# Ordering of the per-sample tap table between the dynamic-weight stage and the result stage on VectorE, in the three-stage software pipeline of the two-block convolution kernel

A Trainium2 kernel in raw Bass, reviewed for correctness before it was run.

## The reference

~~~python
import numpy as np
import jax
import jax.numpy as jnp
def _softmax(x, axis=-1):
    return jax.nn.softmax(x, axis=axis)
def _gelu(x):
    return jax.nn.gelu(x, approximate=True)
def _silu(x):
    return jax.nn.silu(x)
def _sigmoid(x):
    return jax.nn.sigmoid(x)
def _layernorm(x, axis=-1, eps=1e-5):
    m = jnp.mean(x, axis=axis, keepdims=True)
    v = jnp.var(x, axis=axis, keepdims=True)
    return (x - m) / jnp.sqrt(v + eps)
def _scatter_add(tgt, idx, src, axis=0):
    return tgt.at[idx].add(src)
def _segment_sum(src, seg, n):
    return jax.ops.segment_sum(src, seg, n)
kernel_name = 'mk_conv_preact_d2_conv_nchw96_a0aab5'
def setup_inputs(seed: int = 0):
    np.random.seed(seed)
    _w = jnp.asarray
    def _rec_inputs():
        import jax
        import jax.numpy as jnp
        _gk = jax.random.key(seed)
        x = -4.65e-05 + 0.9999 * jax.random.normal(jax.random.fold_in(_gk, 1), (8, 96, 256, 256), jnp.float32)
        return x
    x = _rec_inputs()
    def _L0_conv_setup():
        import jax, jax.numpy as jnp
        import numpy as np
        DIM = 96
        HEADS = 6
        EPS = 1e-12
        def _conv(x, w, padding, groups=1):
            return jax.lax.conv_general_dilated(x, w, window_strides=(1, 1), padding=padding, dimension_numbers=('NCHW', 'OIHW', 'NCHW'), feature_group_count=groups)
        key = jax.random.key(seed)
        k0, k1, k2, k3 = jax.random.split(key, 4)
        B, C, H, W = (8, DIM, 256, 256)
        x = jax.random.normal(k0, (B, C, H, W), dtype=jnp.float32)
        qkv_w = jax.random.normal(k1, (3 * C, C, 1, 1), dtype=jnp.float32) * 0.05
        qkv_dw_w = jax.random.normal(k2, (3 * C, 1, 3, 3), dtype=jnp.float32) * 0.05
        proj_w = jax.random.normal(k3, (C, C, 1, 1), dtype=jnp.float32) * 0.05
        return {'x': x, 'qkv_w': qkv_w, 'qkv_dw_w': qkv_dw_w, 'proj_w': proj_w}
    _L0_conv_all = _L0_conv_setup()
    _L0_conv_in = {k: v for k, v in _L0_conv_all.items() if k in ('qkv_w', 'qkv_dw_w', 'proj_w', )}
    del _L0_conv_all
    def _L1_conv_setup():
        import jax, jax.numpy as jnp
        import numpy as np
        DIM = 96
        K = 3
        STRIDE = 1
        PAD = 1
        RED = 4
        BN_EPS = 1e-05
        def _dynamic_weight(x, w1, gamma, beta, running_mean, running_var, w2, b2):
            pooled = jnp.mean(x, axis=(2, 3))
            h1 = pooled @ w1.T
            h1 = (h1 - running_mean) * jax.lax.rsqrt(running_var + BN_EPS) * gamma + beta
            h1 = jax.nn.sigmoid(h1)
            wdyn = h1 @ w2.T + b2
            return wdyn.reshape(x.shape[0], DIM, K, K)
        def _per_sample_depthwise(x, weight, bias):
            def one(xi, wi):
                out = jax.lax.conv_general_dilated(xi[None], wi[:, None], window_strides=(STRIDE, STRIDE), padding=[(PAD, PAD), (PAD, PAD)], dimension_numbers=('NCHW', 'OIHW', 'NCHW'), feature_group_count=DIM)
                return out[0]
            y = jax.vmap(one)(x, weight)
            return y + bias[None, :, None, None]
        key = jax.random.key(seed)
        ks = jax.random.split(key, 8)
        b, c, h, w = (32, DIM, 128, 128)
        cr = DIM // RED
        return {'x': jax.random.normal(ks[0], (b, c, h, w), jnp.float32), 'w1': jax.random.normal(ks[1], (cr, c), jnp.float32) * 0.1, 'gamma': jnp.ones((cr,), jnp.float32), 'beta': jnp.zeros((cr,), jnp.float32), 'running_mean': jax.random.normal(ks[2], (cr,), jnp.float32) * 0.1, 'running_var': jax.random.uniform(ks[3], (cr,), jnp.float32, 0.5, 1.5), 'w2': jax.random.normal(ks[4], (DIM * K * K, cr), jnp.float32) * 0.1, 'b2': jax.random.normal(ks[5], (DIM * K * K,), jnp.float32) * 0.1, 'bias': jnp.zeros((DIM,), jnp.float32)}
    _L1_conv_all = _L1_conv_setup()
    _L1_conv_in = {k: v for k, v in _L1_conv_all.items() if k in ('w1', 'gamma', 'beta', 'running_mean', 'running_var', 'w2', 'b2', 'bias', )}
    del _L1_conv_all
    return {
        "x": x,
        "L0_conv_qkv_w": _L0_conv_in["qkv_w"],
        "L0_conv_qkv_dw_w": _L0_conv_in["qkv_dw_w"],
        "L0_conv_proj_w": _L0_conv_in["proj_w"],
        "L1_conv_w1": _L1_conv_in["w1"],
        "L1_conv_gamma": _L1_conv_in["gamma"],
        "L1_conv_beta": _L1_conv_in["beta"],
        "L1_conv_running_mean": _L1_conv_in["running_mean"],
        "L1_conv_running_var": _L1_conv_in["running_var"],
        "L1_conv_w2": _L1_conv_in["w2"],
        "L1_conv_b2": _L1_conv_in["b2"],
        "L1_conv_bias": _L1_conv_in["bias"],
    }
def reference(x, L0_conv_qkv_w, L0_conv_qkv_dw_w, L0_conv_proj_w, L1_conv_w1, L1_conv_gamma, L1_conv_beta, L1_conv_running_mean, L1_conv_running_var, L1_conv_w2, L1_conv_b2, L1_conv_bias):
    import jax
    import jax.numpy as jnp
    def _L0_conv_ref(x, qkv_w, qkv_dw_w, proj_w):
        import jax, jax.numpy as jnp
        import numpy as np
        DIM = 96
        HEADS = 6
        EPS = 1e-12
        def _conv(x, w, padding, groups=1):
            return jax.lax.conv_general_dilated(x, w, window_strides=(1, 1), padding=padding, dimension_numbers=('NCHW', 'OIHW', 'NCHW'), feature_group_count=groups)
        B, C, H, W = x.shape
        heads = HEADS
        hd = C // heads
        scale = hd ** (-0.5)
        qkv = _conv(x, qkv_w, 'VALID')
        qkv = _conv(qkv, qkv_dw_w, 'SAME', groups=3 * C)
        q, k, v = jnp.split(qkv, 3, axis=1)
        def rs(t):
            return t.reshape(B, heads, hd, H * W)
        q, k, v = (rs(q), rs(k), rs(v))
        q = q / jnp.maximum(jnp.linalg.norm(q, axis=-1, keepdims=True), EPS)
        k = k / jnp.maximum(jnp.linalg.norm(k, axis=-1, keepdims=True), EPS)
        attn = jnp.einsum('bhcn,bhdn->bhcd', q, k) * scale
        attn = jax.nn.softmax(attn, axis=-1)
        out = jnp.einsum('bhcd,bhdn->bhcn', attn, v).reshape(B, C, H, W)
        return _conv(out, proj_w, 'VALID')
    def _L1_conv_ref(x, w1, gamma, beta, running_mean, running_var, w2, b2, bias):
        import jax, jax.numpy as jnp
        import numpy as np
        DIM = 96
        K = 3
        STRIDE = 1
        PAD = 1
        RED = 4
        BN_EPS = 1e-05
        def _dynamic_weight(x, w1, gamma, beta, running_mean, running_var, w2, b2):
            pooled = jnp.mean(x, axis=(2, 3))
            h1 = pooled @ w1.T
            h1 = (h1 - running_mean) * jax.lax.rsqrt(running_var + BN_EPS) * gamma + beta
            h1 = jax.nn.sigmoid(h1)
            wdyn = h1 @ w2.T + b2
            return wdyn.reshape(x.shape[0], DIM, K, K)
        def _per_sample_depthwise(x, weight, bias):
            def one(xi, wi):
                out = jax.lax.conv_general_dilated(xi[None], wi[:, None], window_strides=(STRIDE, STRIDE), padding=[(PAD, PAD), (PAD, PAD)], dimension_numbers=('NCHW', 'OIHW', 'NCHW'), feature_group_count=DIM)
                return out[0]
            y = jax.vmap(one)(x, weight)
            return y + bias[None, :, None, None]
        weight = _dynamic_weight(x, w1, gamma, beta, running_mean, running_var, w2, b2)
        return _per_sample_depthwise(x, weight, bias)
    def _gn(v, G=32, eps=1e-5):
        B_, C_, H_, W_ = v.shape
        g = v.reshape(B_, G, C_ // G, H_, W_)
        m = jnp.mean(g, axis=(2, 3, 4), keepdims=True)
        s = jnp.var(g, axis=(2, 3, 4), keepdims=True)
        return ((g - m) / jnp.sqrt(s + eps)).reshape(v.shape)
    def _ln_c(v, eps=1e-6):
        m = jnp.mean(v, axis=1, keepdims=True)
        s = jnp.var(v, axis=1, keepdims=True)
        return (v - m) / jnp.sqrt(s + eps)
    def _ln_t(v, eps=1e-5):
        m = jnp.mean(v, axis=-1, keepdims=True)
        s = jnp.var(v, axis=-1, keepdims=True)
        return (v - m) / jnp.sqrt(s + eps)
    def _to_tokens(v):
        B_, C_, H_, W_ = v.shape
        return v.reshape(B_, C_, H_ * W_).transpose(0, 2, 1)
    def _from_tokens(t, like):
        B_, C_, H_, W_ = like.shape
        return t.transpose(0, 2, 1).reshape(B_, C_, H_, W_)
    x = x + _L0_conv_ref(_gn(x), L0_conv_qkv_w, L0_conv_qkv_dw_w, L0_conv_proj_w)
    x = x + _L1_conv_ref(_gn(x), L1_conv_w1, L1_conv_gamma, L1_conv_beta, L1_conv_running_mean, L1_conv_running_var, L1_conv_w2, L1_conv_b2, L1_conv_bias)
    return x
_drawn_inputs = setup_inputs
def setup_inputs(seed=0):
    import zlib
    import numpy as np
    out = dict(_drawn_inputs(seed))
    spreads = {'L1_conv_gamma': (1.0, 0.6), 'L1_conv_beta': (0.0, 0.515), 'L1_conv_bias': (0.0, 0.1)}
    factors = {'L0_conv_qkv_w': 6.448,
     'L0_conv_qkv_dw_w': 6.269,
     'L0_conv_proj_w': 6.134,
     'L1_conv_w1': 200.0,
     'L1_conv_running_var': 200.0,
     'L1_conv_running_mean': 23.289}
    for name, (base, spread) in spreads.items():
        noise = np.random.default_rng([zlib.crc32(name.encode()), seed]).standard_normal(out[name].shape)
        drawn = base * np.exp(spread * noise) if base else spread * noise
        out[name] = jnp.asarray(drawn.astype(out[name].dtype))
    for name, factor in factors.items():
        out[name] = (out[name] * factor).astype(out[name].dtype)
    return out
~~~

## The kernel before

This version failed with a data race:

~~~text
RaceCondition: Single-core race (core 0)
READ(par_all) without proper synchronization with prior op WRITE(par_all) which is DVE instruction #5730, but this READ is only synchronized with DVE instructions through #5729.
Prior Instruction I-7429 : DVE TensorTensor wait:S[dve_dyn]>=127 out=[dt.float32@par_all_set+11:[[312, 128], [13, 24], [1, 2]]] in=[dt.float32@par_all_set+9:[[312, 128], [13, 24], [0, 2]], dt.float32@constants_set+472:[[730, 128], [0, 24], [1, 2]]] op=AluOpType.mult  update:S[dve_dyn]++1
Current Instruction I-7445 : DVE TensorScalarPtr out=[dt.float32@par_set:[[39, 128], [1, 39]]] in=[dt.float32@par_all_set:R[DVE_tmp_7450][[312, 128], [1, 39]], 1] op0=AluOpType.mult reverse0=False op1=AluOpType.bypass reverse1=False apply_transpose=False is_tensor_scalar_addr=False is_scalar_tensor_tensor=False is_tensor_tensor_scan=False negate_second_output=False  update:S[par_taken]++1
~~~

Parts that the change does not touch are left out, as marked.

~~~python
from contextlib import ExitStack
import numpy as np
import concourse.bass as bass
from concourse import mybir
B, C, H, W = 8, 96, 256, 256
HEADS = 6
HD = C // HEADS
GN_GROUPS = 32
CPG = C // GN_GROUPS
RED = 24
K1 = C + 1
K2 = K1 + 1
QK = 2 * C
GN_EPS = 1e-5
BN_EPS = 1e-5
NORM_EPS = 1e-12
TAPS = 9
WP = W + 4
WB = W + 2
U = 8
UK = 4
NK = H // (U * UK)
RK = U * UK
NU = H // U
RING = 16
LAG = 6
LAGS = [(0, dy) for dy in range(3)] + [(dx, dy) for dx in (1, 2) for dy in range(-2, 3)]
NL = len(LAGS)
LAG_W = 5 * K2
V_TAPS = (1, 2, 3, 5, 6, 7, 8)
Y_TAPS = tuple(range(1, TAPS))
CG = 4
BL = 128 // CG
NG = C // CG
GK = NG // NK
NV = TAPS + 2
NP = NV + 2
PAIRS = H // 2
UP = U // 2
EDGES = [(i, n) for i in range(2) for n in range(3)] + [(i, n) for i in (2, 3) for n in range(2)]
EP = (W + 2) // 3
UNIT_OPS = "vvvyvvyvvyyyy"
assert UNIT_OPS.count("v") == len(V_TAPS) and UNIT_OPS.count("y") * UK == GK * len(Y_TAPS)
COLS = {}
# ... lines 45 to 49 left out
NCONST = _at
# ... lines 51 to 65 left out
PE_ATT = (["means0", "folded", "folded_vT", "folded_v"] + [f"lag_w{j}" for j in range(7)]
          + [f"lag_qk{d}" for d in range(NL)] + [f"ring{j}" for j in range(10)]
          + ["ring_qk", "dots_t", "logits", "attn_proj", "middle"])
DVE_ATT = (["lags0", "squares0", "sums0", "sumsq0", "mean0", "meansq0", "var0", "vareps0", "rstd0", "fold_diag0",
# ... lines 70 to 73 left out
ACT_ATT = (["lags1", "lags2", "std0", "folded_vT", "folded_v"] + [f"lag_w{j}" for j in range(7)]
           + [f"ring{j}" for j in range(10)] + ["norm", "exp"])
PE_DYN = ["means1", "hidden", "dynamic", "spread"]
DVE_DYN = ["sums1", "mean1", "meansq1", "var1", "vareps1", "rstd1", "channel1", "pooled", "dyn_b2", "taps1",
           "taps1_res", "col_mean", "col_bias", "columns", "taps_spread", "edge_means"]
ACT_DYN = ["std1", "gate"]
def at(steps, name):
    return steps.index(name) + 1
def build(nc, x, qkv_wT, dw_t, lag_t, dw_rep, dw_v, proj_wT, w1T, bn, w2T, b2, bias, const, ends, out):
    f32 = mybir.dt.float32
    f32r = mybir.dt.float32r
    ALU = mybir.AluOpType
    ACT = mybir.ActivationFunctionType
    AX = mybir.AxisListType.X
    x1_dram = nc.dram_tensor("x1", [B, C * H + 2, W], f32, kind="Internal").ap()
    coef_dram = nc.dram_tensor("coef", [C, NL, 2 * QK], f32, kind="Internal").ap()
    N_PA, N_DA, N_AA = len(PE_ATT), len(DVE_ATT), len(ACT_ATT)
    N_PD, N_DD, N_AD = len(PE_DYN), len(DVE_DYN), len(ACT_DYN)
    with ExitStack() as ctx:
        def sb(name, shape, dt=f32):
            return ctx.enter_context(nc.sbuf_tensor(name, shape, dt))
        def sem(name):
            return ctx.enter_context(nc.semaphore(name))
# ... lines 97 to 162 left out
        def ps(name):
            return ctx.enter_context(nc.psum_tensor(name, [128, 512], f32))
# ... lines 165 to 187 left out
        pe_att, dve_att, act_att = sem("pe_att"), sem("dve_att"), sem("act_att")
        pe_dyn, dve_dyn, act_dyn = sem("pe_dyn"), sem("dve_dyn"), sem("act_dyn")
        pads_zeroed = sem("pads_zeroed")
        xs_loaded = [sem(f"xs_loaded_{j}") for j in range(GK)]
# ... lines 192 to 196 left out
        SETUP_DMAS = 12
        NVT, NYT = len(V_TAPS), len(Y_TAPS)
        VP = PAIRS + 1
# ... lines 200 to 317 left out
        def _(pe):
# ... lines 319 to 331 left out
            def step(s, lags_, conv):
# ... lines 333 to 380 left out
                        o = x1_bank[p % 2][0:C, :]
                        nc.tensor.matmul(o, mid_w[:, :], xp[c % 2][:, 2 * p:2 * p + 2, :], start=True, stop=False)
                        if p == 0:
                            pe.wait_ge(v_tap, (b * NU + unit + 1) * NVT)
                        nc.tensor.matmul(o, out_w[:, :], v_sum[:, 2 * p:2 * p + 2, :], start=False,
                                         stop=True).then_inc(x1_ready, 1)
                def turn(k, first=False):
                    for c in range(UK):
                        if conv:
                            v_pairs(c, k)
                        if lags_:
                            for r in range(c * U, (c + 1) * U):
                                turn_row(k, r, first)
                                if not first:
                                    pe.wait_ge(row_lo, a * H + k * RK + r - LAG + 3)
                                    lag_row(r + RING - LAG, -2, 2)
                                elif r >= LAG:
                                    pe.wait_ge(row_lo, a * H + r - LAG + 3)
                                    lag_row(r - LAG, -min(r - LAG, 2), 2)
                        if conv:
                            x1_pairs(c, k)
                if lags_:
                    if conv:
                        pe.wait_ge(dve_att, a * N_DA)
                    for dx in range(3):
                        n = (3 if dx == 0 else 5) * K2
                        nc.tensor.matmul(acc[dx][0:K1, 0:n], const_("zero", 128)[:, 0:K1], ct[:, 0:n],
                                         start=True, stop=False, skip_group_check=True)
                if conv:
                    if not lags_:
                        pe.wait_ge(dve_att, s * N_DA)
                    pe.wait_ge(xp_loaded[0], b * NU * 16 + 32)
                    nc.tensor.matmul(x1_bank[0][0:C, 0:W], v_foldT[:, :], xp[0][:, 0, :], start=True,
                                     stop=True).then_inc(v_ready, 1)
                    pe.wait_ge(v_kept, b * VP + 1)
                if lags_:
                    turn(0, first=True)
                    with pe.Fori(1, NK) as k:
                        turn(k)
                else:
                    with pe.Fori(0, NK) as k:
                        turn(k)
                def dyn_step(ins):
                    ins.then_inc(pe_dyn, 1)
                def dve_d(name):
                    pe.wait_ge(dve_dyn, b * N_DD + at(DVE_DYN, name))
                def tail_row(q):
                    if lags_:
                        pe.wait_ge(row_lo, a * H + min(q + 3, H))
                        return lag_row(q % RING, -2, min(2, H - 1 - q))
                small = bank[3]
                for n in range(LAG):
                    ins = tail_row(H - LAG + n)
                    if conv and n == 1:
                        dve_d("sums1")
                        dyn_step(nc.tensor.matmul(small[0:C, 0:2], const_("avg_sum", C), st1[:, :], start=True,
                                                  stop=True))
                    if conv and n == 3:
                        dve_d("pooled")
                        dyn_step(nc.tensor.matmul(small[0:RED, 0:1], w_1T[:, :], gm1[:, 6:7], start=True, stop=True))
                    if conv and n == 4:
                        pe.wait_ge(act_dyn, b * N_AD + at(ACT_DYN, "gate"))
                        for t in range(TAPS):
                            i2 = nc.tensor.matmul(small[0:C, t:t + 1], w_2T[:, t, :], hid[:, :], start=True,
                                                  stop=True)
                        dyn_step(i2)
                if lags_:
                    ins.then_inc(lags_summed, 1)
                if conv:
                    dve_d("columns")
                    dyn_step(nc.tensor.matmul(small[:, 0:NG * NV], const_("spread", C), cols1[:, :, :],
                                              start=True, stop=True))
                    dve_d("edge_means")
                if lags_:
                    attention(a)
            def attention(b):
                def step(ins):
                    ins.then_inc(pe_att, 1)
                def dve(name):
                    pe.wait_ge(dve_att, b * N_DA + at(DVE_ATT, name))
                def act(name):
                    pe.wait_ge(act_att, b * N_AA + at(ACT_ATT, name))
                small = bank[4]
                dve("sumsq0")
                step(nc.tensor.matmul(small[0:C, 0:2], const_("avg_sum", C), st0[:, :], start=True, stop=True))
                dve("fold0")
                step(nc.tensor.matmul(bank[2][0:K1, 0:QK], fold[:, :], w_qkvT[:, 0:QK], start=True, stop=True))
                step(nc.tensor.matmul(bank[3][0:K1, 0:C], fold[:, :], w_qkvT[:, QK:3 * C], start=True, stop=True))
                step(nc.tensor.matmul(bank[3][0:C, C:C + K1], w_qkvT[:, QK:3 * C], fold[:, :], start=True, stop=True))
                dve("folded_qk")
                act("lags2")
                for j in range(7):
                    if j >= 2:
                        act(f"lag_w{j - 2}")
                    for d in range(2 * j, min(2 * j + 2, NL)):
                        dx, i = (0, d) if d < 3 else (1 + (d - 3) // 5, (d - 3) % 5)
                        ins = nc.tensor.matmul(bank[j % 2][0:K1, (d % 2) * QK:(d % 2 + 1) * QK],
                                               lags[:, dx, i * K2:i * K2 + K1], w_fold[:, :], start=True, stop=True)
                    step(ins)
                act("folded_v")
                for d in range(NL):
                    act(f"lag_w{d // 2}")
                    if d >= 3:
                        dve(f"lag_dots{d - 3}")
                    for half in range(2):
                        ins = nc.tensor.matmul(bank[2 + d % 3][0:C, half * QK:(half + 1) * QK],
                                               lagw[:, d, half * C:(half + 1) * C], w_fold[:, :],
                                               start=True, stop=True)
                    step(ins)
                dve("ring_taps")
                pe.wait_ge(edges_taken, (b + 1) * NU)
                pe.wait_ge(edge_rows_loaded, (b + 1) * 32)
                def ring_dots(j):
                    act(f"ring{j}")
                    side, _ = EDGES[j]
                    n = EP if side < 2 else 128
                    for half in range(2):
                        ins = nc.tensor.matmul(acc[0][0:C, half * QK:(half + 1) * QK],
                                               ring_sb[0:n, j % 2, half * C:(half + 1) * C], ring_sb[0:n, j % 2, :],
                                               start=(j == 0 and half == 0), stop=(j == len(EDGES) - 1),
                                               skip_group_check=True)
                    return ins
                act("lags2")
                dve("lags0")
                for j, (side, piece) in enumerate(EDGES):
                    n = EP if side < 2 else 128
                    if j >= 2:
                        act(f"ring{j - 2}")
                    for t in range(3):
                        if side < 2:
                            src = edge_rows[:, side, piece * EP + t:piece * EP + t + EP]
                            tap = (1 - side) * 6 + t
                        else:
                            src = edge_cols[:, side - 2, piece * 128 + t:piece * 128 + t + 128]
                            tap = 3 * t + (3 - side) * 2
                        ins = nc.tensor.matmul(bank[j % 2][0:n, 0:QK], src, ring_w[:, tap, :],
                                               start=(t == 0), stop=(t == 2))
                    step(ins)
                    if j >= 1:
                        ring_dots(j - 1)
                step(ring_dots(len(EDGES) - 1))
                dve("dots_ring")
                step(nc.tensor.transpose(small[0:C, 0:C], dots2[:, C:QK], ident_c))
                dve("dots_k")
                step(nc.tensor.transpose(small[0:C, 0:C], att[:, 1, :], ident_c))
                dve("attn")
                step(nc.tensor.matmul(small[0:C, 0:C], att[:, 4, :], w_projT[:, :], start=True, stop=True))
                dve("middle_tap")
                step(nc.tensor.matmul(bank[2][0:K1, 0:C], v_fold[:, :], mid_tap[:, :], start=True, stop=True))
            step(0, True, False)
            with pe.Fori(1, B) as s:
                step(s, True, True)
            step(B, False, True)
        @block.vector
        def _(dve):
            dve.wait_ge(setup_loaded, 16 * SETUP_DMAS)
            for d in range(NL):
                dve.wait_ge(setup_pe, d + 1)
                nc.vector.tensor_scalar(lag_coef[:, d, :], bank[d % 5][0:C, 0:2 * QK], 0.5 if d == 0 else 1.0, None,
                                        ALU.mult).then_inc(setup_dve, 1)
            nc.vector.tensor_scalar(bn_sb[:, 2:3], bn_in[:, 3:4], BN_EPS, None, ALU.add).then_inc(setup_dve, 1)
            dve.wait_ge(setup_act, 1)
            nc.vector.reciprocal(bn_sb[:, 2:3], bn_sb[:, 3:4]).then_inc(setup_dve, 1)
            dve.wait_ge(setup_dve, NL + 2)
            nc.vector.tensor_tensor(bn_sb[:, 0:1], bn_sb[:, 2:3], bn_in[:, 0:1], ALU.mult).then_inc(setup_dve, 1)
            dve.wait_ge(setup_dve, NL + 3)
            nc.vector.tensor_tensor(bn_sb[:, 3:4], bn_sb[:, 0:1], bn_in[:, 2:3], ALU.mult).then_inc(setup_dve, 1)
            dve.wait_ge(setup_dve, NL + 4)
            nc.vector.tensor_tensor(bn_sb[:, 1:2], bn_in[:, 1:2], bn_sb[:, 3:4], ALU.subtract).then_inc(setup_dve, 1)
            dve.wait_ge(setup_dve, NL + 5)
            ident_c = const_("ident", C)[:, 0:C]
            def step(s, lags_, conv, result):
                a, b, d = s, s - 1, s - 2
                def low_half(k, r):
                    dve.wait_ge(row_hi, a * H + k * RK + r + 1)
                    turned = bank[r % 2][:, 0:4 * K2].rearrange("p (s c) -> p s c", c=K2)[:, :, 0:K1]
                    nc.vector.tensor_tensor(xt_lo[:, r % RING, :, 0:K1], turned,
                                            xt_hi[:, r % RING, :, 0:K1].bitcast(f32), ALU.subtract).then_inc(row_lo, 1)
                def v_op(k, c, n):
                    unit = k * UK + c
                    if n == 0:
                        dve.wait_ge(v_begun, b * NU + unit + 1)
                    else:
                        dve.wait_ge(v_tap, (b * NU + unit) * NVT + n)
                    t = V_TAPS[n]
                    dy, dx = t // 3, t % 3
                    nc.vector.scalar_tensor_tensor(v_sum, vb[c % 2][:, dy:dy + U, dx:dx + W], v_dw[:, t:t + 1],
                                                   v_sum, ALU.mult, ALU.add).then_inc(v_tap, 1)
                def y_op(k, j, n):
                    group = d * NG + k * GK + j
                    if n == 0:
                        dve.wait_ge(y_begun, group + 1)
                    else:
                        dve.wait_ge(y_tap, group * NYT + n)
                    t = Y_TAPS[n]
                    dy, dx = t // 3, t % 3
                    nc.vector.scalar_tensor_tensor(ys[j], xs[j][:, dy:dy + U, dx:dx + W], par[:, j, t:t + 1],
                                                   ys[j], ALU.mult, ALU.add).then_inc(y_tap, 1)
                def turn(k):
                    if result:
                        dve.wait_ge(par_taken, d * NK + k)
                        dve.wait_ge(y_tap, (d * NG + k * GK) * NYT)
                        nc.vector.tensor_scalar(par[:, :, :], par_all[:, bass.ds(k * GK, GK), :], 1.0, None,
                                                ALU.mult).then_inc(par_taken, 1)
                    ny = 0
                    for c in range(UK):
                        nv, row = 0, 0
                        for n, op in enumerate(UNIT_OPS):
                            while lags_ and row * len(UNIT_OPS) <= n * U:
                                low_half(k, c * U + row)
                                row += 1
                            if op == "v":
                                if conv:
                                    v_op(k, c, nv)
                                nv += 1
                            else:
                                if result:
                                    y_op(k, ny // NYT, ny % NYT)
                                ny += 1
                        assert not lags_ or row == U
                with dve.Fori(0, NK) as k:
                    turn(k)
                if conv:
                    dynamic(b)
                if lags_:
                    attention(a, result)
            def group_scale(gm, mom, tag, step, after, pe, act):
                pe("means" + tag)
                step(nc.vector.tensor_copy(gm[:, 0:1], mom[:, 0:1]))
                after("mean" + tag)
                step(nc.vector.tensor_tensor(gm[:, 1:2], gm[:, 0:1], gm[:, 0:1], ALU.mult))
                after("meansq" + tag)
                step(nc.vector.tensor_tensor(gm[:, 2:3], mom[:, 1:2], gm[:, 1:2], ALU.subtract))
                after("var" + tag)
                step(nc.vector.tensor_scalar(gm[:, 3:4], gm[:, 2:3], 0.0, GN_EPS, ALU.max, ALU.add))
                act("std" + tag)
                step(nc.vector.reciprocal(gm[:, 5:6], gm[:, 4:5]))
            def dynamic(b):
                def after(name):
                    dve.wait_ge(dve_dyn, b * N_DD + at(DVE_DYN, name))
                def pe(name):
                    dve.wait_ge(pe_dyn, b * N_PD + at(PE_DYN, name))
                def act(name):
                    dve.wait_ge(act_dyn, b * N_AD + at(ACT_DYN, name))
                def step(ins):
                    ins.then_inc(dve_dyn, 1)
                small = bank[3]
                dve.wait_ge(x1_summed, (b + 1) * NK)
                step(nc.vector.reduce_sum(st1[:, :], x1_mom[:, :, :], AX))
                group_scale(gm1, small[0:C, 0:2], "1", step, after, pe, act)
                step(nc.vector.tensor_scalar(gm1[:, 7:8], st1[:, 0:1], 1.0 / (H * W), gm1[:, 0:1],
                                             ALU.mult, ALU.subtract))
                after("channel1")
                step(nc.vector.tensor_tensor(gm1[:, 6:7], gm1[:, 7:8], gm1[:, 5:6], ALU.mult))
                pe("dynamic")
                step(nc.vector.tensor_tensor(dyn[:, :], small[0:C, 0:TAPS], b_2[:, :], ALU.add))
                after("dyn_b2")
                step(nc.vector.tensor_scalar(vec1[:, 0:TAPS], dyn[:, :], gm1[:, 5:6], None, ALU.mult))
                after("taps1")
                step(nc.vector.tensor_scalar(vec1[:, 4:5], vec1[:, 4:5], 1.0, None, ALU.add))
                step(nc.vector.tensor_scalar(vec1[:, TAPS:TAPS + 1], gm1[:, 0:1], -1.0, None, ALU.mult))
                step(nc.vector.tensor_tensor(vec1[:, TAPS + 1:NV], gm1[:, 0:1], b_out[:, :], ALU.add))
                after("col_bias")
                step(nc.vector.tensor_tensor(cols1[:, :, :], const_("group_of", C).unsqueeze(2).to_broadcast([C, NG, NV]),
                                             vec1[:, :].unsqueeze(1).to_broadcast([C, NG, NV]), ALU.mult))
                pe("spread")
                step(nc.vector.tensor_copy(par_all[:, :, 0:NV],
                                           small[:, 0:NG * NV].rearrange("p (g n) -> p g n", n=NV)))
                after("taps_spread")
                step(nc.vector.tensor_tensor(par_all[:, :, NV:NP],
                                             par_all[:, :, TAPS:TAPS + 1].to_broadcast([128, NG, 2]),
                                             const_("inside", 128).unsqueeze(1).to_broadcast([128, NG, 2]), ALU.mult))
            def attention(b, result):
                small = bank[4]
                def after(name):
                    dve.wait_ge(dve_att, b * N_DA + at(DVE_ATT, name))
                def pe(name):
                    dve.wait_ge(pe_att, b * N_PA + at(PE_ATT, name))
                def act(name):
                    dve.wait_ge(act_att, b * N_AA + at(ACT_ATT, name))
                def step(ins):
                    ins.then_inc(dve_att, 1)
                dve.wait_ge(lags_summed, b + 1)
                dve.wait_ge(x1_stored, b * NU * 16)
                step(nc.vector.tensor_copy(lags[:, 0, 0:3 * K2], acc[0][0:K1, 0:3 * K2]))
                after("lags0")
                step(nc.vector.tensor_tensor(sq0[:, :], lags[0:C, 0, 0:C], ident_c, ALU.mult))
                step(nc.vector.tensor_copy(st0[:, 0:1], lags[0:C, 0, C:K1]))
                after("squares0")
                step(nc.vector.reduce_sum(st0[:, 1:2], sq0[:, :], AX))
                group_scale(gm0, small[0:C, 0:2], "0", step, after, pe, act)
                after("rstd0")
                step(nc.vector.tensor_scalar(fold[:, 0:C], ident_c, gm0[:, 5:6], None, ALU.mult))
                step(nc.vector.tensor_scalar(fold[:, C:K1], gm0[:, 0:1], gm0[:, 5:6], -1.0, ALU.mult, ALU.mult))
                pe("folded")
                step(nc.vector.tensor_copy(w_fold[:, :], bank[2][0:K1, 0:QK]))
                after("folded_qk")
                step(nc.vector.tensor_tensor(ring_w, w_fold[:, :].unsqueeze(1).to_broadcast([K1, TAPS, QK]),
                                             dw_all[:, :, :], ALU.mult))
                dve.wait_ge(coef_loaded, (b + 1) * 16)
                if result:
                    for j in range(GK):
                        dve.wait_ge(y_stored[j], (b - 1) * NK * 16)
                for d in range(NL):
                    pe(f"lag_qk{d}")
                    step(nc.vector.tensor_tensor(dots_all[:, d, :], bank[2 + d % 3][0:C, 0:2 * QK], lag_coef[:, d, :],
                                                 ALU.mult))
                after(f"lag_dots{NL - 1}")
                step(nc.vector.reduce_sum(dots[:, :], dots_all.rearrange("p d a -> p a d"), AX))
                pe("ring_qk")
                after("dots")
                step(nc.vector.scalar_tensor_tensor(dots2[:, :], acc[0][0:C, 0:2 * QK], -0.5, dots[:, :],
                                                    ALU.mult, ALU.add))
                after("dots_ring")
                own_in = dots2[:, :].rearrange("p (a c) -> p a c", c=C)[:, 0:4:3, :]
                step(nc.vector.tensor_tensor(own[:, :, :], own_in, ident_c.unsqueeze(1).to_broadcast([C, 2, C]),
                                             ALU.mult))
                after("own")
                step(nc.vector.reduce_sum(nrm[:, 0:2], own[:, :, :], AX))
                after("own_sum")
                step(nc.vector.tensor_scalar(nrm[:, 2:4], nrm[:, 0:2], 2.0, NORM_EPS ** 2, ALU.mult, ALU.max))
                act("norm")
                step(nc.vector.reciprocal(nrm[:, 6:8], nrm[:, 4:6]))
                after("norm_inv")
                step(nc.vector.tensor_scalar(nrm[:, 8:9], nrm[:, 6:7], HD ** -0.5, None, ALU.mult))
                pe("dots_t")
                step(nc.vector.tensor_tensor(att[:, 0, :], small[0:C, 0:C], dots2[:, QK:QK + C], ALU.add))
                after("dots_kq")
                step(nc.vector.tensor_scalar(att[:, 1, :], att[:, 0, :], nrm[:, 7:8], None, ALU.mult))
                pe("logits")
                step(nc.vector.scalar_tensor_tensor(att[:, 2, :], small[0:C, 0:C], nrm[:, 8:9],
                                                    const_("off_head", C), ALU.mult, ALU.add))
                after("masked")
                step(nc.vector.reduce_max(nrm[:, 9:10], att[:, 2, :], AX))
                after("max")
                step(nc.vector.tensor_scalar(nrm[:, 0:1], nrm[:, 9:10], -1.0, None, ALU.mult))
                act("exp")
                step(nc.vector.reciprocal(nrm[:, 2:3], nrm[:, 1:2]))
                after("sum_inv")
                step(nc.vector.tensor_scalar(att[:, 4, :], att[:, 3, :], nrm[:, 2:3], None, ALU.mult))
                pe("attn_proj")
                step(nc.vector.tensor_copy(out_w[:, :], small[0:C, 0:C]))
                after("out_w")
                step(nc.vector.tensor_scalar(mid_tap[:, :], out_w[:, :], v_dw[:, 4:5], None, ALU.mult))
                pe("middle")
                step(nc.vector.tensor_tensor(mid_w[:, :], bank[2][0:K1, 0:C], const_("ident", K1)[:, 0:C], ALU.add))
            pipeline(dve, step)
        @block.scalar
        def _(eng):
            eng.wait_ge(setup_dve, NL + 1)
            nc.scalar.activation(bn_sb[:, 3:4], bn_sb[:, 2:3], ACT.Sqrt).then_inc(setup_act, 1)
            def copy(dst, src, **more):
                return nc.scalar.activation(dst, src, ACT.Copy, **more)
            def step(s, lags_, conv, result):
                a, b, d = s, s - 1, s - 2
                def high_half(k, r):
                    eng.wait_ge(row_turned, a * H + k * RK + r + 1)
                    turned = bank[r % 2][:, 0:4 * K2].rearrange("p (s c) -> p s c", c=K2)[:, :, 0:K1]
                    copy(xt_hi[:, r % RING, :, 0:K1], turned).then_inc(row_hi, 1)
                def outer_columns(k, c):
                    copy(edge_cols[:, :, bass.ds(1 + (k * UK + c) * U, U)],
                         xc[c % 2][:, :, 2:2 + W:W - 1].rearrange("p r e -> p e r")).then_inc(edges_taken, 1)
                def v_rows(k, c):
                    unit = k * UK + c
                    for p in range(UP):
                        eng.wait_ge(v_ready, b * VP + 1 + unit * UP + p + 1)
                        src = v_bank[p % 2][0:C, :].rearrange("p (r w) -> p r w", w=W)
                        if p == UP - 1:
                            copy(vb[(c + 1) % 2][:, 0:2, 1:1 + W], src)
                        copy(vb[c % 2][:, 2 + 2 * p:4 + 2 * p, 1:1 + W], src).then_inc(v_kept, 1)
                    eng.wait_ge(v_kept, b * VP + 1 + (unit + 1) * UP)
                    eng.wait_ge(x1_ready, b * PAIRS + unit * UP)
                    nc.scalar.activation(v_sum, vb[c % 2][:, 0:U, 0:W], ACT.Identity,
                                         scale=v_dw[:, 0:1]).then_inc(v_begun, 1)
                def x1_rows(k, c):
                    unit = k * UK + c
                    eng.wait_ge(x1_stored, (b * NU + unit) * 16)
                    for p in range(UP):
                        eng.wait_ge(x1_ready, b * PAIRS + unit * UP + p + 1)
                        src = x1_bank[p % 2][0:C, :]
                        copy(rows_out[0:C, 2 * p * W:(2 * p + 2) * W], src,
                             accum_out=mom_turn[:, 0, c * UP + p:c * UP + p + 1])
                        nc.scalar.activation(src, src, ACT.Square, accum_out=mom_turn[:, 1, c * UP + p:c * UP + p + 1]).then_inc(
                            x1_copied, 1)
                    eng.wait_ge(x1_copied, b * PAIRS + (unit + 1) * UP)
                    eng.dma_start(bass.AP(x1_dram.tensor, b * ((C * H + 2) * W) + W + unit * (U * W),
                                          [[H * W, C], [1, U * W]]),
                                  rows_out[0:C, :]).then_inc(x1_stored, 16)
                    if c == UK - 1:
                        copy(x1_mom[:, :, bass.ds(k * (UK * UP), UK * UP)], mom_turn[:, :, :]).then_inc(x1_summed, 1)
                def begin_group(k, j):
                    group = d * NG + k * GK + j
                    eng.wait_ge(xs_loaded[j], (d * NK + k + 1) * 16)
                    eng.wait_ge(par_taken, d * NK + k + 1)
                    for rows, scale, column in ((slice(0, 1), const_("inside", 128)[:, 0:1], NV),
                                                (slice(U + 1, U + 2), const_("inside", 128)[:, 1:2], NV + 1),
                                                (slice(1, U + 1), 1.0, TAPS)):
                        part = xs[j][:, rows, 1:1 + W]
                        nc.scalar.activation(part, part, ACT.Identity, scale=scale,
                                             bias=par[:, j, column:column + 1]).then_inc(xs_centred, 1)
                    eng.wait_ge(xs_centred, (group + 1) * 3)
# ... lines 782 to 804 left out
                if conv:
                    eng.wait_ge(dve_dyn, b * N_DD + at(DVE_DYN, "vareps1"))
                    nc.scalar.activation(gm1[:, 4:5], gm1[:, 3:4], ACT.Sqrt).then_inc(act_dyn, 1)
                    eng.wait_ge(pe_dyn, b * N_PD + at(PE_DYN, "hidden"))
# ... lines 809 to 844 left out
def kernel(x, L0_conv_qkv_w, L0_conv_qkv_dw_w, L0_conv_proj_w, L1_conv_w1, L1_conv_gamma, L1_conv_beta,
# ... lines 846 to 875 left out
    args = [nc.dram_tensor(name, a.shape, mybir.dt.from_np(a.dtype), kind="ExternalInput").ap()
            for name, a in arrays.items()]
    out = nc.dram_tensor("out", (B, C, H, W), mybir.dt.float32, kind="ExternalOutput").ap()
# ... lines 879 to 882 left out
~~~

## The change

The kernel pipelines samples over three stages: Gram and lag sums for sample `s`, the first block's convolution for `s - 1`, and the per-sample depthwise result for `s - 2`. `dynamic(b)` builds `par_all`, the table of taps, means and biases for all channel groups. Each result turn copies its three groups' slice into `par`. The change makes every result turn wait on `dve_dyn` until all dynamic steps of sample `d` have completed before it reads `par_all`, so that the copy is ordered in every pipeline step, including the draining one without an attention stage.

~~~diff
--- before.py
+++ after.py
@@ -577,8 +577,9 @@
                     nc.vector.scalar_tensor_tensor(ys[j], xs[j][:, dy:dy + U, dx:dx + W], par[:, j, t:t + 1],
                                                    ys[j], ALU.mult, ALU.add).then_inc(y_tap, 1)
                 def turn(k):
                     if result:
+                        dve.wait_ge(dve_dyn, (d + 1) * N_DD)
                         dve.wait_ge(par_taken, d * NK + k)
                         dve.wait_ge(y_tap, (d * NG + k * GK) * NYT)
                         nc.vector.tensor_scalar(par[:, :, :], par_all[:, bass.ds(k * GK, GK), :], 1.0, None,
                                                 ALU.mult).then_inc(par_taken, 1)
~~~

## The check

The check is the build for the chip, then a run in the instruction-level simulator with its race detector on. The run must end, and the outputs must be finite and agree with the reference within bounds. The ways it can end:

A. it passes
B. a data race: two accesses to the same memory (SBUF, PSUM or DRAM) that nothing orders, a PSUM bank conflict among them
C. a semaphore race: a wait that different increments can meet, or an increment or clear that is not ordered with a wait and can change what the wait sees
D. deadlock or hang: instructions wait on each other for ever, whether the build finds the cycle, the simulator stops, or the run times out
E. NaN or inf turns up in an output or on the way
F. wrong values: finite, but they differ from the reference by more than the check allows
G. a read of memory that was never written or still holds another tile's data, or an access out of bounds
H. the build refuses the kernel: no space, an operand or instruction that the hardware rules do not allow, or a check of the builder such as low-precision accumulation
I. the chip stops the program with an error

## The review, before the run

**The reported race.** `par_all[:, :, NV:NP]` is written by the last instruction of `dynamic(b)` (`edge_means`). The next result stage reads it through `par_all[:, bass.ds(k * GK, GK), :]`. The failing write waited for `dve_dyn >= 127 = 7*16 + 15`, so it belongs to sample 7.

In steps that have a lags stage, `attention` runs between the two, and its many waits order them. Step `B` runs `dynamic(7)` with no attention, and step `B + 1` starts reading at once. VectorE program order does not make this read safe; the Trainium skill's VectorE page says that the drain between instructions is no data fence.

**The new wait.** `DVE_DYN` has 16 names. `dynamic` makes 16 increments:
- one for `sums1`;
- five in `group_scale`;
- two for `channel1` and `pooled`;
- five from `dyn_b2` to `col_bias`;
- three for `columns`, `taps_spread` and `edge_means`.

With `d = s - 2`, the wait is for `(d + 1) * 16 = (s - 1) * 16`. On entry to step `s`, `dynamic(0..s-2)` has been issued, which is exactly `(s - 1) * 16`. The first result step needs 16 and the last needs 128. Nothing later has to run first, so there is no deadlock, and the value is not one short. Only VectorE increments `dve_dyn`, in order, so there is no ambiguous wait. The expression has the same form as others on loop registers, such as `(b + 1) * NK`.

**The reverse direction.** `taps_spread` overwrites `par_all` after `pe("spread")`. TensorE reaches that after waiting for `columns`, which VectorE issues after all turns of the step. The old reads are therefore complete.

**`par`.**
- VectorE writes it after `y_tap >= (d*NG + k*GK)*NYT`, so all taps of the previous turn are done.
- ScalarE's reads of the old `par` precede `y_begun`, and the first tap of each group waits for that.
- ScalarE reads the new `par` after `par_taken >= d*NK + k + 1`.
- VectorE's tap reads are ordered through ScalarE's `y_begun`.

None of these depends on attention or on the convolution.

**Tap chain in the drain step.** Each `y_op` with `n > 0` waits for `y_tap >= group*NYT + n`. Without `v` or `low_half` work between them, the in-place `ys[j]` updates are still explicitly ordered. The counts fit: six `y` slots times `UK = 4` is 24, which equals `GK * 8`.

**Dynamic arithmetic.**
- `vec1` holds taps times rstd, with 1 added to the centre tap for the residual. It also holds `-mean` and `mean + bias`.
- Halo rows are scaled by `inside` and biased by `-mean * inside`, so they become zero outside the image, as the padding requires.
- The `after` and `act` waits cover each read of `gm1`, `dyn` and `vec1`.

**Attention arithmetic.** The transposes, the key scale by `nrm[:, 7:8]`, the query scale by `nrm[:, 8:9]`, the mask, the softmax and the projection fit the reference. The centre tap and identity enter through `mid_w`. No inf or NaN source is visible: variance is clamped and norms are floored.

**Least trusted place.** This is the drain step on the engines whose code is left out: the loads of `xs`, the stores of `ys`, and the first ScalarE tap. A wait there written for an attention that does not exist after sample 7 would hang. A missing wait for the last `x1` store would race. The earlier run reached the first instruction of this step, and the `xs` loads for it could well have been issued during `dynamic(7)`, so part of this was probably exercised. `dots_all` seems to share space with `ys`; the `y_stored` waits guard that, and `par_taken` orders the later `ys` writes behind the attention.

The output comparison has not yet been reached in the version before, so a value error is not excluded by that run.

A 0.72, B 0.09, C 0.02, D 0.04, E 0.02, F 0.08, G 0.01, H 0.01, I 0.01

Forecast: A

## The result

The version passed the check.

## Why

**The fault before.** The unordered write is the last instruction of `dynamic(b)`. Its printed wait, `S[dve_dyn]>=127`, is `after("taps_spread")`. With 16 names in `DVE_DYN` that is 7*16 + 15, so `b` is 7.

That wait orders the previous instruction, `taps_spread`, which fits the tool's "only synchronized with DVE instructions through #5729". Only the `edge_means` write, #5730, was left open.

The two older waits could not close it. `par_taken` counts earlier copies into `par`. At `k = 0`, `y_tap >= (d*NG + k*GK)*NYT` counts taps of earlier samples, all issued before `dynamic(7)`.

**Why sample 7 and not the others.** While `lags_` holds, `attention(a, result)` follows `dynamic(b)`. Its `after("lags0")` waits on a VectorE instruction issued after `edge_means`, and VectorE completes in order. Step `B` has no attention, so nothing stood between the write and the first copy.

**The new wait.** `dve.wait_ge(dve_dyn, (d + 1) * N_DD)` stands directly before the copy's other waits. With `d = s - 2` it asks for `(s - 1) * 16`. That is the number of increments issued by samples 0 to `s - 2`: 16 for the first result step and 128 for the last. `dynamic` makes 1 + 5 + 2 + 5 + 3 = 16 increments. For `k` from 1 to 7 the wait is already met and does no harm.

**Slips that would have broken it (not run).**
- `d * N_DD` asks for 112 in the last step. That is already met, so the race stays.
- `(d + 2) * N_DD` asks for 32 in the first result step, where 16 have been issued. VectorE would wait on its own later increments and hang.
- A wait placed after the copy would leave the copy of turn 0 unordered, so the race stays.

**The reverse direction.** `taps_spread` overwrites `par_all` only after `pe("spread")`. TensorE issues that matmul after `dve_d("columns")`, and VectorE issues `columns` after every turn of the step. The old copies are complete by then.

**The `par` copy.** `y_tap >= (d*NG + k*GK)*NYT` covers the previous turn's taps, and `par_taken >= d*NK + k + 1` in `begin_group` holds ScalarE back. The tap count closes: six `y` slots times `UK = 4` is 24, equal to `GK` times eight taps.

**What decides.** The two versions differ in one line. The version without it failed on this pair of accesses, and the version with it passed, value comparison included. Parts of the drain step on the other engines, and the first ScalarE tap, lie in lines left out. The pass shows that they raised no fault, not which wait protects them. The margin of the value comparison is not shown.

## On a chip

No run on a chip is shown, so agreement of values there and timing are open. The added wait may matter on silicon too: the Trainium skill's VectorE page reports cases on trn2 in which one VectorE instruction read stale data that the instruction just before it wrote, with no semaphore between them. In one of those cases the stale part was the tail of the write; the copy at `k = 0` reads the first three groups, so whether it would have been stale is not shown.

## The review in hindsight

The forecast was right. The deciding step was the count: "On entry to step `s`, `dynamic(0..s-2)` has been issued, which is exactly `(s - 1) * 16`." It rules out both a wait that is too weak and one that VectorE could never meet. Tying `127 = 7*16 + 15` to sample 7 also explained why only the draining step raced.

One step was thinner than it should be. The review says of attention that "its many waits order them" and names none. The line to quote was `after("lags0")`: it waits on an instruction that VectorE issues after `edge_means`.

The review placed its least trust in the drain step on engines whose code is left out. That was fair, since no printed line could close it, and the pass removed the doubt for the simulator.

## What to carry to other kernels

When a software pipeline drops a stage in its last steps, list the orderings that this stage gave by accident, and give each consumer its own wait on the producer's count. Program order on VectorE is not such an ordering: here two VectorE instructions raced. Then compute the wait at the first and last trip and compare it with the increments already issued: a value below the count of the last write that the consumer reads leaves that write open, and a value above the increments already issued hangs when the waiter is also the only producer.
